# A change to a kernel

A Trainium2 kernel in Tile. Each change is traced through the code before it is run; then its result is given, and at the end why.

## The inputs

From the reference program:

~~~python
kernel_name = 'mk_gnn_ffn_d1_gnn_r16_c94e8f'
~~~

The reference program's inputs, by name, type and shape:

~~~text
x: float32 [3125, 768]
src: int32 [50000]
dst: int32 [50000]
L0_gnn_W1: float32 [768, 768]
L0_gnn_a_src1: float32 [8, 96]
L0_gnn_a_dst1: float32 [8, 96]
L0_gnn_b1: float32 [768]
L0_gnn_W2: float32 [768, 768]
L0_gnn_a_src2: float32 [1, 768]
L0_gnn_a_dst2: float32 [1, 768]
L0_gnn_b2: float32 [768]
L0_ffn_router_w: float32 [8, 768]
L0_ffn_probe_w: float32 [24, 768]
L0_ffn_router_emb: float32 [8, 24]
L0_ffn_fatigue: float32 [8]
L0_ffn_energy: float32 [8]
L0_ffn_w_fast1: float32 [8, 768, 192]
L0_ffn_w_slow1: float32 [8, 768, 192]
L0_ffn_h_fast1: float32 [8, 768, 192]
L0_ffn_m_gate1: float32 [8]
L0_ffn_b1: float32 [8, 192]
L0_ffn_w_fast2: float32 [8, 192, 768]
L0_ffn_w_slow2: float32 [8, 192, 768]
L0_ffn_h_fast2: float32 [8, 192, 768]
L0_ffn_m_gate2: float32 [8]
L0_ffn_b2: float32 [8, 768]
~~~

## The kernel

This version passes the check below. Parts that the changes do not touch are left out, as marked.

~~~python
import math
from contextlib import ExitStack
import numpy as np
import concourse.bass as bass
import concourse.tile as tile
from concourse import mybir
F32 = mybir.dt.float32
F16 = mybir.dt.float16
BF = mybir.dt.bfloat16
I32 = mybir.dt.int32
AF = mybir.ActivationFunctionType
OP = mybir.AluOpType
AX = mybir.AxisListType
PSUM = bass.MemoryType.PSUM
DRAM = bass.MemoryType.DRAM
N = 3125
C = 768
E = 50000
NT = 25
NP = NT * 128
NB = 49
ET = 9
EC = 391
EP = 51456
LO = [0, 0, 8, 16, 24, 32, 40, 40, 40]
WIN = 24
RW = 16 + 2 * C
GW = RW + 32
H1 = 8
# ... lines 30 to 37 stand in the diff
def constants():
    p = np.arange(128)
    c16 = np.zeros((128, 128 + 64 + ET * WIN + 128 + 128 + MT), np.float16)
    c16[:, :128] = np.eye(128)
    c16[:, 128:192] = np.arange(64)
    o = 192 + ET * WIN
    c16[:, 192:o] = (np.array(LO)[:, None] + np.arange(WIN)).reshape(-1)
    c16[:, o:o + 128] = p[:, None] < p[None, :]
    c16[:, o + 128:o + 256] = p
    c16[:, o + 256:] = np.arange(MT)
    c32 = np.zeros((128, 128 + 126 + 126 + 8 + 2 + MT + NT), np.float32)
    c32[:, :128] = np.eye(128)
    j = np.arange(126)
    c32[:, 128:254] = 64 * (j // ET)
    c32[:, 254:380] = np.array(LO)[j % ET]
    c32[:, 380:388] = np.arange(8)
    c32[:, 388] = 128 - p
    c32[:, 389] = p < N - 128 * (NT - 1)
    c32[:, 390:390 + MT] = np.arange(MT)
    c32[:, 390 + MT:] = 31 - np.arange(NT)
    return {"c16": c16, "c32": c32}
class K:
    pass
def build(tc, a, upto=99):
    nc = tc.nc
    V, A, T, G, SY = nc.vector, nc.scalar, nc.tensor, nc.gpsimd, nc.sync
    es = ExitStack()
    with es:
        per = es.enter_context(tc.tile_pool(name="per", bufs=1))
        dram = es.enter_context(tc.tile_pool(name="dram", bufs=1, space=DRAM))
        pstack = es.enter_context(ExitStack())
        gnn = pstack.enter_context(tc.tile_pool(name="gnn", bufs=1, side="right"))
        def dtile(name, shape, dt):
            if name in a:
                return a[name]
            return dram.tile(shape, dt, name=name)
        tab1 = dtile("tab1", [NP, RW // 2], I32)
        tab2 = dtile("tab2", [NP, RW // 2], I32)
        c16 = per.tile([128, 448 + ET * WIN + MT], F16)
        SY.dma_start(c16, a["c16"])
        c32 = per.tile([128, 390 + MT + NT], F32)
        SY.dma_start(c32, a["c32"])
        idh = c16[:, 0:128]
        iota64 = c16[:, 128:192]
        iwin = c16[:, 192:192 + ET * WIN].rearrange("p (t d) -> p t d", t=ET)
        o = 192 + ET * WIN
        tril = c16[:, o:o + 128]
        iota128 = c16[:, o + 128:o + 256]
        iota56h = c16[:, o + 256:]
        idf = c32[:, 0:128]
        iota8 = c32[:, 380:388]
        iota56 = c32[:, 390:390 + MT]
        NFL = 256
        flg = per.tile([128, 2, NFL], F32)
        V.memset(flg, 0.0)
        nflag = [0, 0]
        def flag(kind=0):
            nflag[kind] += 1
            return flg[:, kind, nflag[kind] - 1:nflag[kind]]
        idx = gnn.tile([128, NB * ET], I32)
        drel = gnn.tile([128, NB * ET], F16)
        alall = gnn.tile([128, NT, 16], F32)
        aldm = gnn.tile([128, NB, 2, 2, 16], F16)
        V.memset(aldm, 0.0)
        ones = per.tile([128, 128], F16)
        V.memset(ones, 1.0)
        w2h = gnn.tile([128, 6, C], F16)
        w2l = gnn.tile([128, 6, C], F16)
        v2 = gnn.tile([96, 8, 4], F16)
        rwh = gnn.tile([128, 6, 2, RR], F16)
        w1d = dram.tile([8, 128, W1W], F16, name="w1d")
        w2d = dram.tile([8, 97, W2W], F16, name="w2d")
        tab3 = dtile("tab3", [NP, C], I32)
        rt = per.tile([128, NT, RR], F32)
        rf = per.tile([128, 6, RR], F32)
        b1c = gnn.tile([96, H1], F32)
        SY.dma_start(b1c, a["b1"].rearrange("(h p) -> p h", h=H1))
        lnb = gnn.tile([128, 1], F32)
        V.memset(lnb, 14 * math.log(2.0))
        def rsqrt(out, var, t, scale, eps=1e-5):
# ... lines 118 to 211 left out
        with ExitStack() as p1:
# ... lines 213 to 263 left out
            def prep_w1(k):
# ... lines 265 to 267 left out
                for j in range(2):
                    tm = sb.tile([128, C], F32, name="tm")
                    (V, G)[j].tensor_tensor(tm, w1r[k], avec[:, j], op=OP.mult)
# ... lines 271 to 281 left out
            cnt = one.tile([128, NB + 1], F32)
            cnth = one.tile([128, NB + 1], F16)
            cjunk = one.tile([128, EC], F16)
            stf = one.tile([128, NB + 1], F32)
            sti = one.tile([128, NB + 1], I32)
# ... lines 287 to 291 left out
            def starts():
                V.tensor_copy(cnth, cnt)
                ps = pp.tile([128, NB + 1], F32, name="misc")
# ... lines 295 to 297 left out
                d = one.tile([128, NB], F32)
                V.tensor_tensor(d, stf[:, 1:], stf[:, :NB], op=OP.subtract)
# ... lines 300 to 353 left out
            def moe1(e):
# ... lines 355 to 357 left out
                G.tensor_tensor(r[0], r[0], r[2], op=OP.add)
# ... lines 359 to 363 left out
                SY.dma_start(w1d[e][:, 0:W1W - 192], o.rearrange("p k l c -> p (k l c)"))
            def moe2(e):
# ... lines 366 to 370 left out
                G.tensor_tensor(r[0][0:96], r[0][0:96], r[2][0:96], op=OP.add)
# ... lines 372 to 376 left out
                SY.dma_start(w2d[e], o.rearrange("p k l c -> p (k l c)"))
            def moe_bias():
# ... lines 379 to 385 left out
                G.memset(br, 0.0)
# ... lines 387 to 389 left out
                SY.dma_start(w1d.rearrange("e p c -> p e c")[:, :, W1W - 192:], br)
# ... lines 391 to 443 left out
            for i in range(NT):
# ... lines 445 to 453 left out
                if i < 7:
                    counts(7 * i, min(7 * i + 7, NB))
                if i == 7:
                    counts(NB, NB + 1)
# ... lines 458 to 462 left out
                if 10 <= i < 20:
                    for b in range(5 * (i - 10), min(NB, 5 * (i - 9))):
# ... lines 465 to 511 left out
        for j in range(3):
            g = big[:, j * ET * GW:(j + 1) * ET * GW].rearrange("p (t c) -> p t c", t=ET)
            G.memset(g[:, :, RW:], 0.0)
            GB.append(g)
        w2s = big[0:97, 0:8 * W2W].rearrange("p (e c) -> p e c", e=8)
        w1s = big[:, 8 * W2W:].rearrange("p (e c) -> p e c", e=8)
# ... lines 518 to 521 left out
        for j in range(2):
            r = mid.tile([128, 3, 2, H1], BF, name=f"rd{j}")
            V.memset(r, 0.0)
            RD.append(r)
        later = [[] for _ in range(5)]
        def layer(lp, pp, tab, H, aldm, smm, epi, bg=None, last=None):
# ... lines 528 to 531 left out
            def gather(b, t):
                G.indirect_dma_start(out=GB[b % 3][:, t, 0:RW].bitcast(I32), out_offset=None, in_=tab,
                                     in_offset=bass.IndirectOffsetOnAxis(ap=idx[:, ET * b + t:ET * b + t + 1], axis=0))
            def oh(b):
                OH[b] = lp.tile([128, ET + 1, 64], F16, name="oh", bufs=4)
                V.tensor_tensor(OH[b][:, :ET], iota64[:, None, :].to_broadcast([128, ET, 64]),
                                drel[:, ET * b:ET * b + ET, None].to_broadcast([128, ET, 64]), op=OP.is_equal)
                V.memset(OH[b][:, ET], 0.0)
            def tr(b):
                pt = pp.tile([128, 5, 128], F16, name="pt")
                for j in range(5):
                    T.transpose(pt[:, j, :], OH[b][:, 2 * j:2 * j + 2, :], idh)
                OT[b] = lp.tile([128, 5, 128], F16, name="oT", bufs=3)
                A.activation(OT[b], pt, AF.Copy)
            def ex(b):
                EE[b] = pp.tile([128, 512], F32, name="erz", bufs=2)
                e = EE[b][:, 0:10 * NCH].rearrange("p (j q n) -> p j (q n)", j=5, q=2)
                for j in range(5):
                    for hl in range(2):
                        T.matmul(e[:, j, :], OT[b][:, j, :], aldm[:, b, hl].rearrange("p q n -> p (q n)"),
                                 start=(hl == 0), stop=(hl == 1))
            def wt1(b):
                e = EE[b][:, 0:10 * NCH].rearrange("p (t n) -> p t n", n=NCH)[:, 0:ET]
                g = GB[b % 3][:, :, 0:2 * H].bitcast(F32)
                wk = AL[b] = K()
                u = lp.tile([128, ET, H], F32, name="u")
                V.tensor_tensor(u, e[:, :, 0:H], g, op=OP.add)
                V.scalar_tensor_tensor(u, u, 0.2, u, op0=OP.mult, op1=OP.max)
                V.tensor_tensor(u, u, e[:, :, H:], op=OP.subtract)
                wk.w = lp.tile([128, ET, H], F32, name="w")
                A.activation(wk.w, u, AF.Exp, bias=lnb, scale=2.0 ** -6)
                wk.mk = lp.tile([128, ET, WIN], mybir.dt.int16, name="mk")
                V.tensor_tensor(wk.mk, iwin, drel[:, ET * b:ET * b + ET, None].to_broadcast([128, ET, WIN]),
                                op=OP.is_equal)
                V.tensor_scalar(wk.w, wk.w, 2.0 ** 15, None, op0=OP.min)
                wk.h = lp.tile([128, 2, ET, H], F16, name="wh")
                A.activation(wk.h[:, 0], wk.w, AF.Copy)
                V.tensor_scalar(wk.mk, wk.mk, -1.0, None, op0=OP.mult)
                V.tensor_tensor(wk.h[:, 1], wk.w, wk.h[:, 0], op=OP.subtract)
            def zz(b):
                z = EE[b][:, 400:400 + H]
                wk = AL[b]
                for t in range(ET):
                    for hl in range(2):
                        T.matmul(z, OH[b][:, t:t + 2, :].rearrange("p t d -> p (t d)"), wk.h[:, hl, t, :],
                                 start=(t == 0 and hl == 0), stop=(t == ET - 1 and hl == 1))
            def wt2(b):
                z = EE[b][0:64, 400:400 + H]
                zc = lp.tile([64, H], F32, name="zc")
                V.tensor_scalar(zc, z, 1e-30, None, op0=OP.max)
                V.reciprocal(zc, zc)
                rd = RD[b % 2]
                rb = rd[0:64, :, 0, 0:H]
                V.tensor_copy(rb[:, 0], zc)
                V.tensor_tensor(zc, zc, rb[:, 0], op=OP.subtract)
                V.tensor_copy(rb[:, 1], zc)
                V.tensor_tensor(rb[:, 2], zc, rb[:, 1], op=OP.subtract)
                A.activation(rd[64:128, :, 1, 0:H], rb, AF.Copy)
            def rr(b):
                r = EE[b][:, 320:320 + 10 * H].rearrange("p (j q n) -> p j q n", j=5, q=2)
                for j in range(5):
                    for s in range(3):
                        T.matmul(r[:, j], OT[b][:, j, :], RD[b % 2][:, s, :, 0:H], start=(s == 0), stop=(s == 2))
            def wt3(b):
                r = EE[b][:, 320:320 + 10 * H].rearrange("p (t n) -> p t n", n=H)[:, 0:ET]
                wk = AL[b]
                wk.al = lp.tile([128, ET, H], F32, name="al")
                V.scalar_tensor_tensor(wk.al, wk.w, 2.0 ** 14, r, op0=OP.mult, op1=OP.mult)
                wk.ap = lp.tile([128, ET, 2, H, 2], F16, name="ap")
                A.activation(wk.ap[:, :, 0], wk.al[:, :, :, None].to_broadcast([128, ET, H, 2]), AF.Copy)
            def wt4(b):
                wk = AL[b]
                V.tensor_tensor(wk.ap[:, :, 1], wk.al[:, :, :, None].to_broadcast([128, ET, H, 2]), wk.ap[:, :, 0],
                                op=OP.subtract)
                S[b] = lp.tile([128, ET, 2, H, WIN], F16, name="S")
                V.tensor_tensor(
                    S[b].bitcast(I32).rearrange("p t l h d -> p t (l h) d"),
                    wk.mk.bitcast(I32)[:, :, None, :].to_broadcast([128, ET, 2 * H, WIN // 2]),
                    wk.ap.bitcast(I32).rearrange("p t l h d -> p t (l h) d").to_broadcast([128, ET, 2 * H, WIN // 2]),
                    op=OP.bitwise_and)
            with tc.manual_schedule():
                for b in range(3):
                    for t in range(ET):
                        gather(b, t)
# ... lines 616 to 621 stand in the diff
                    if on(1):
# ... lines 623 to 628 stand in the diff
                        for t in range(0, 4):
                            smm(it, t, S[it])
                            if on(3):
                                gather(it + 3, t)
                    some(2, 1)
                    if on(1):
                        zz(it + 1)
                    if on(3):
                        oh(it + 3)
                    some(0, 1)
                    some(2, 1)
                    if on(1):
                        wt2(it + 1)
                        rr(it + 1)
                    if on(0):
                        for t in range(4, ET):
                            smm(it, t, S[it])
                            if on(3):
                                gather(it + 3, t)
                    some(1, 1)
                    if on(1):
                        wt3(it + 1)
                        wt4(it + 1)
                    some(1, 4)
                    some(3, 3)
                    if on(2):
                        ex(it + 2)
                    if on(3):
# ... lines 657 to 663 stand in the diff
                    todo = [list(x) for x in later]
                    for x in later:
                        x.clear()
                    def step(n):
                        for f in todo[n]:
                            f()
                        steps[n]()
                    if on(1):
                        wt1(it + 1)
                    step(0)
                    if on(0):
                        for t in range(0, 4):
                            smm(it, t, S[it])
                            if on(3):
                                gather(it + 3, t)
                    if on(1):
                        zz(it + 1)
                    if on(0):
                        for t in range(4, 7):
                            smm(it, t, S[it])
                            if on(3):
                                gather(it + 3, t)
                    if on(3):
                        oh(it + 3)
                    if on(1):
                        wt2(it + 1)
                        rr(it + 1)
                    step(1)
                    if on(1):
                        wt3(it + 1)
                    if on(0):
                        for t in range(7, ET):
                            smm(it, t, S[it])
                            if on(3):
                                gather(it + 3, t)
                    step(2)
                    if on(1):
                        wt4(it + 1)
                    step(3)
                    if on(2):
                        ex(it + 2)
                    if on(3):
                        tr(it + 3)
                    step(4)
        al2 = mid.tile([128, NT, 2], F32)
        with ExitStack() as l1:
            lp = l1.enter_context(tc.tile_pool(name="l1", bufs=2))
            pp = l1.enter_context(tc.tile_pool(name="l1p", bufs=1, space=PSUM))
            Y, VH, VL = {}, {}, {}
            def smm1(b, t, S):
                if t == 0:
                    Y[b] = pp.tile([128, H1, 2, 64], F32, name="Y", bufs=2)
                y, g, lo = Y[b], GB[b % 3], LO[t]
                for h in range(H1):
                    c = 16 + D1 * h
                    T.matmul(y[:, h, :, lo:lo + WIN], g[:, t, c:c + 128], S[:, t, :, h, :],
                             start=(t == 0 and h % 4 == 0), stop=False, skip_group_check=True)
                    T.matmul(y[:, h, 0, lo:lo + WIN], g[:, t, c + C:c + C + 128], S[:, t, 0, h, :],
                             start=False, stop=(t == ET - 1), skip_group_check=True)
            def epi1(b):
                y = Y.pop(b)
                i, par = divmod(b, 2)
                q = K()
                def s0():
                    q.a = lp.tile([96, H1, 64], F32, name="ea")
                    for h in range(H1):
                        A.activation(q.a[:, h], y[0:96, h, 0], AF.Identity, bias=b1c[:, h:h + 1], scale=2.0 ** -20)
                def s1():
                    V.scalar_tensor_tensor(q.a, y[0:96, :, 1], 2.0 ** -20, q.a, op0=OP.mult, op1=OP.add)
                    q.e = lp.tile([96, H1, 64], F32, name="ee")
                    A.activation(q.e, q.a, AF.Exp)
                def s2():
                    V.tensor_scalar(q.a, q.a, 0.0, -1.0, op0=OP.max, op1=OP.add)
                def s3():
                    V.scalar_tensor_tensor(q.a, q.e, 1.0, q.a, op0=OP.min, op1=OP.add)
                    if par == 0:
                        VH[i] = lp.tile([96, H1, 128], F16, name="vh")
                        VL[i] = lp.tile([96, H1, 128], F16, name="vl")
                        if b == NB - 1:
                            V.memset(VH[i], 0.0)
# ... lines 744 to 748 left out
                def s4():
                    if par == 0 and b < NB - 1:
# ... lines 751 to 772 left out
                    later[1].append(lo)
                    later[3].append(fin)
                return [s0, s1, s2, s3, s4]
            layer(lp, pp, tab1, H1, aldm, smm1, epi1)
        def drive(gen, bg):
            def run():
                try:
                    bg[next(gen)].append(run)
# ... lines 781 to 784 left out
        for ph in range(2):
            m = (MA, MT - MA)[ph]
# ... lines 787 to 791 left out
            LS.append(q)
        def lists(one, bank, ph):
            n, m, L = (PA, NT)[ph], (MA, MT - MA)[ph], LS[ph]
# ... lines 795 to 822 left out
            while d < n + 1:
# ... lines 824 to 844 left out
            if ph == 0:
                V.tensor_scalar(rse, ts, -1.0, float(MA), op0=OP.mult, op1=OP.add)
# ... lines 847 to 898 left out
                                slt[:, n0:n0 + w, None].to_broadcast([128, w, m]), op=OP.is_equal)
                V.tensor_tensor(om[:, 0:w], oe[:, 0:w, None, :].to_broadcast([128, w, 4, m]),
                                vx[:, n0:n0 + w, :, None].to_broadcast([128, w, 4, m]), op=OP.mult)
                yield 2
                acc = bank()[:, 0:4 * m]
                for x in range(w):
                    T.matmul(acc, op_[:, x], om[:, x].rearrange("p a b -> p (a b)"), start=(x == 0), stop=(x == w - 1))
                yield 3
                af = ac.rearrange("p a b -> p (a b)")
                if n0 == 0:
                    V.tensor_copy(af, acc)
                else:
                    V.tensor_tensor(af, af, acc, op=OP.add)
            R = NP if ph else 128 * PA
            V.scalar_tensor_tensor(ac[:, 0], ac[:, 0], 128.0, ac[:, 1], op0=OP.mult, op1=OP.add)
            V.tensor_scalar(L.idm, ac[:, 0], -1.0, 4096.0, op0=OP.mult, op1=OP.add)
            V.tensor_scalar(ac[:, 0], ac[:, 0], float(4096 - R + 1), None, op0=OP.max)
            V.tensor_scalar(L.idg, ac[:, 0], -1.0, 4096.0, op0=OP.mult, op1=OP.add)
            V.tensor_tensor(L.gs, ac[:, 2], ac[:, 3], op=OP.add)
            V.tensor_scalar(L.gs, L.gs, 2.0 ** -24, None, op0=OP.mult)
        alm2 = mid.tile([128, NB, 2, 2, 2], F16)
        V.memset(alm2, 0.0)
        with ExitStack() as l2:
            one = l2.enter_context(tc.tile_pool(name="l2c", bufs=1))
            pp = l2.enter_context(tc.tile_pool(name="l2q", bufs=1, space=PSUM))
            mx = one.tile([128, 2], F32)
            M2 = one.tile([128, 2], F32)
            V.tensor_reduce(mx[:, 0:1], al2[:, :, 0], op=OP.max, axis=AX.X)
            V.tensor_reduce(mx[:, 1:2], al2[:, :, 0], op=OP.min, axis=AX.X)
            V.tensor_scalar(mx[:, 1:2], mx[:, 1:2], -1.0, None, op0=OP.mult)
            colmax(one, pp, M2, mx, 2)
            V.tensor_tensor(mx[:, 0:1], M2[:, 0:1], M2[:, 1:2], op=OP.add)
            V.tensor_scalar(flag(1), mx[:, 0:1], 64.0 * 11.0, None, op0=OP.is_gt)
            alm = one.tile([128, NT, 2], F32)
            almh = one.tile([128, 2, NT, 2], F16)
            V.tensor_copy(alm[:, :, 0], al2[:, :, 1])
            V.tensor_scalar(alm[:, :, 1], al2[:, :, 1], M2[:, 0:1], None, op0=OP.add)
            V.scalar_tensor_tensor(alm[:, :, 1], alm[:, :, 1], 0.2, alm[:, :, 1], op0=OP.mult, op1=OP.max)
            V.tensor_copy(almh[:, 0], alm)
            V.scalar_tensor_tensor(almh[:, 1], alm, 1.0, almh[:, 0], op0=OP.mult, op1=OP.subtract, accum_out=flag())
            for hl in range(2):
                for par in range(2):
                    for q in range(2):
                        nb = NT - par
                        (SY, A)[hl].dma_start(alm2[64 * q:64 * q + 64, par::2, hl, q, :],
                                              almh[64 * par:64 * par + 64, hl, 0:nb, :])
        out = a["out"]
        with ExitStack() as l2:
            lp = l2.enter_context(tc.tile_pool(name="l2", bufs=2))
            one = l2.enter_context(tc.tile_pool(name="l2d", bufs=1))
            pp = l2.enter_context(tc.tile_pool(name="l2p", bufs=1, space=PSUM))
            b2b = one.tile([128, C], F32)
            t = a["b2"]
            A.dma_start(b2b, bass.AP(tensor=t.tensor, offset=t.offset, ap=[[0, 128], [1, C]]))
            tn2 = one.tile([128, 3, 5], F32)
            mv2 = one.tile([128, NT, 2], F32)
            rs2 = one.tile([128, NT], F32)
            nm2 = one.tile([128, NT], F32)
            Y, YH, YL, XB = {}, {}, {}, {}
            def smm2(b, t, S):
                if t == 0:
                    Y[b] = pp.tile([128, 6, 64], F32, name="Y", bufs=2)
                y, g, lo = Y[b], GB[b % 3], LO[t]
                for k in range(6):
                    c = 16 + 128 * k
                    for j, (cc, hl) in enumerate(((c, 0), (c, 1), (c + C, 0))):
                        T.matmul(y[:, k, lo:lo + WIN], g[:, t, cc:cc + 128], S[:, t, hl, 0, :],
                                 start=(t == 0 and k == 0 and j == 0), stop=(t == ET - 1 and j == 2),
                                 skip_group_check=True)
            bg = [[], [], [], []]
            LG = 3
            Q = {}
            def pair(i):
                q = Q[i] = K()
                def w2mm(k0):
                    if k0 == 0:
                        q.ps = pp.tile([128, 1024], F32, name="X")
                    for k in range(k0, k0 + 3):
                        for j, (y, w) in enumerate(((YH[i], w2h), (YH[i], w2l), (YL[i], w2h))):
                            for n0, n1 in ((0, 512), (512, C)):
                                T.matmul(q.ps[:, n0:n1], y[:, k, :], w[:, k, n0:n1], start=(k == 0 and j == 0),
                                         stop=(k == 5 and j == 2))
                    if k0 == 3:
                        bg[1].append(x1)
                def x1():
                    q.x = lp.tile([128, C], F32, name="x1", bufs=LG + 2)
                    V.scalar_tensor_tensor(q.x, q.ps[:, 0:C], 2.0 ** -14, XB.pop(i), op0=OP.mult, op1=OP.add)
                    SY.dma_start(out[128 * i:128 * i + 128, :], q.x)
                    bg[1].append(stats)
                def stats():
                    st = lp.tile([128, 2, 6], F32, name="st")
                    V.bn_stats(st[:, 0], q.x[:, 0:384])
                    V.bn_stats(st[:, 1], q.x[:, 384:768])
                    V.bn_aggr(mv2[:, i], st)
                    if (i % LG == LG - 1 and i < 21) or i in (22, 23, 24):
                        g = i // LG * LG if i < 23 else i
                        rsqrt(rs2[:, g:i + 1], mv2[:, g:i + 1, 1], tn2, 16.0)
                        V.scalar_tensor_tensor(nm2[:, g:i + 1], mv2[:, g:i + 1, 0], -1.0, rs2[:, g:i + 1],
                                               op0=OP.mult, op1=OP.mult)
                        for j in range(g, i + 1):
                            bg[1].append(Q[j].ln)
                            bg[1].append(Q[j].lo)
                def ln():
                    q.n = lp.tile([128, C], F32, name="xn")
                    A.activation(q.n, q.x, AF.Identity, scale=rs2[:, i:i + 1], bias=nm2[:, i:i + 1])
                    q.t = lp.tile([128, 2 * C], F16, name="xr", bufs=3)
                    A.activation(q.t[:, 0:C], q.n, AF.Copy)
                def lo():
                    V.tensor_tensor(q.t[:, C:], q.n, q.t[:, 0:C], op=OP.subtract)
                    SY.dma_start(tab3[128 * i:128 * i + 128, :], q.t.bitcast(I32))
                    q.T = lp.tile([128, 12, 128], F16, name="xT")
                    bg[2].append(lambda: tr(0))
                    bg[2].append(lambda: tr(6))
                    bg[2].append(rtr)
                q.ln, q.lo = ln, lo
                def tr(k0):
                    pt = pp.tile([128, 6, 128], F16, name="pt")
                    for k in range(6):
                        T.transpose(pt[:, k, :], q.t[:, 128 * (k0 + k):128 * (k0 + k) + 128], idh)
                    A.activation(q.T[:, k0:k0 + 6], pt, AF.Copy)
                def rtr():
                    r = pp.tile([128, 512], F32, name="rt")
                    for k in range(6):
                        for j, (xl, hl) in enumerate(((0, 0), (0, 1), (6, 0))):
                            T.matmul(r[:, 0:RR], q.T[:, k + xl, :], rwh[:, k, hl], start=(k == 0 and j == 0),
                                     stop=(k == 5 and j == 2))
                    A.activation(rt[:, i], r[:, 0:RR], AF.Copy)
                    if i == PA - 1:
                        bg[3].append(drive(first(), bg))
                bg[0].append(lambda: w2mm(0))
                bg[0].append(lambda: w2mm(3))
            def epi2(b):
                y = Y.pop(b)
                i, par = divmod(b, 2)
                s = slice(64 * par, 64 * par + 64)
                if par == 0:
                    YH[i] = lp.tile([128, 6, 128], F16, name="yh")
                    YL[i] = lp.tile([128, 6, 128], F16, name="yl")
                    XB[i] = lp.tile([128, C], F32, name="xb")
                    SY.dma_start(XB[i], a["x"][128 * i:128 * i + 128, :])
                    if b == NB - 1:
                        V.memset(YH[i], 0.0)
                        V.memset(YL[i], 0.0)
                A.activation(YH[i][:, :, s], y, AF.Copy, scale=2.0 ** -14)
                def lo():
                    V.scalar_tensor_tensor(YL[i][:, :, s], y, 2.0 ** -14, YH[i][:, :, s], op0=OP.mult,
                                           op1=OP.subtract, accum_out=flag())
                    if par == 0:
                        bg[1].append(lambda: V.tensor_tensor(XB[i], XB[i], b2b, op=OP.add))
                    if par == 1 or b == NB - 1:
                        pair(i)
                bg[1].insert(0, lo)
            q3 = one.tile([128, NT, 24], F32)
            tn3 = one.tile([128, 3, NT], F32)
            gn = route_const(mid, tn3, q3)
            def first():
                yield from route_part(one, rt, gn, tn3, q3, roh, rgt, 0, PA)
                yield from lists(one, lambda: pp.tile([128, 512], F32, name="rt"), 0)
# ... lines 1057 to 1065 stand in the diff
        if "d_al2" in a:
            SY.dma_start(a["d_al2"], al2)
            SY.dma_start(a["d_flg2"], flg.rearrange("p a b -> p (a b)"))
        if upto == 2:
            return
        if upto == 3:
            return
        pstack.close()
        with ExitStack() as m:
            one = m.enter_context(tc.tile_pool(name="moc", bufs=1))
            sb = m.enter_context(tc.tile_pool(name="mo", bufs=2))
            pp = m.enter_context(tc.tile_pool(name="mop", bufs=1, space=PSUM))
            on16 = one.tile([128, 128], F16)
            G.memset(on16, 0.0)
            G.memset(on16[0:1], 16.0)
            G.memset(on16[32:33], 16.0)
            HT, S1 = [], []
            for j in range(2):
                h = one.tile([97, 2, 2, 128], F16, name=f"HT{j}")
                G.memset(h, 0.0)
                G.memset(h[96:97, 0, 0], 64.0)
                HT.append(h)
            for j in range(3):
                h = one.tile([128, W1W + 32], F16, name=f"S1{j}")
                G.memset(h[:, W1W:], 0.0)
                S1.append(h)
            yp = pp.tile([128, 2, C], F32, name="yp")
            q3 = one.tile([128, NT, 24], F32)
            tn3 = one.tile([128, 3, NT], F32)
            XG, S2, XT2 = {}, {}, {}
            def lst(t):
                return (LS[0], t, 128 * PA) if t < MA else (LS[1], t - MA, NP)
            def gather(t):
                L, u, R = lst(t)
                XG[t] = sb.tile([128, 2 * C], F16, name="xg", bufs=7)
                G.indirect_dma_start(out=XG[t].bitcast(I32), out_offset=None, in_=tab3[0:R],
                                     in_offset=bass.IndirectOffsetOnAxis(ap=L.idg[:, u:u + 1], axis=0))
            def stage(t):
                L, u, R = lst(t)
                S2[t] = sb.tile([97, W2W], F16, name="s2", bufs=4)
                r = V.value_load(L.ei[0:1, u:u + 1], min_val=0, max_val=7)
                V.tensor_copy(S1[t % 3][:, 0:W1W], w1s[:, bass.ds(r, 1), :].rearrange("p a b -> p (a b)"))
                V.tensor_copy(S2[t], w2s[:, bass.ds(r, 1), :].rearrange("p a b -> p (a b)"))
            def tr(t):
                pt = pp.tile([128, 16, 128], F16, name="pt")
                xg = XG.pop(t)
                for k in range(12):
                    T.transpose(pt[:, k + (2 if k > 5 else 0), :], xg[:, 128 * k:128 * k + 128], idh)
                XT2[t] = sb.tile([128, 12, 128], F16, name="xT")
                A.activation(XT2[t][:, 0:6], pt[:, 0:6], AF.Copy)
                A.activation(XT2[t][:, 6:12], pt[:, 8:14], AF.Copy)
            def mm1(t):
                hp = pp.tile([128, 2, 256], F32, name="hp", bufs=2)
                s1, xT = S1[t % 3], XT2.pop(t)
                for c in range(2):
                    for k in range(6):
                        for j, (hl, xl) in enumerate(((0, 0), (0, 6), (1, 0))):
                            o = (2 * k + hl) * 192 + 96 * c
                            T.matmul(hp[:, c, 0:128], s1[:, o:o + 128], xT[:, k + xl, :], start=(k == 0 and j == 0),
                                     stop=False)
                    o = 12 * 192 + 96 * c
                    T.matmul(hp[:, c, 0:128], s1[:, o:o + 128], on16, start=False, stop=True)
                rl = sb.tile([96, 2, 128], F32, name="rl")
                A.activation(rl, hp[0:96, :, 0:128], AF.Relu, scale=2.0 ** -9)
                hq = sb.tile([96, 2, 128], F32, name="hq")
                V.tensor_tensor(hq, rl, rl, op=OP.mult)
                ht = HT[t % 2]
                A.activation(ht[0:96, 0], hq, AF.Copy)
                V.scalar_tensor_tensor(ht[0:96, 1], hq, 1.0, ht[0:96, 0], op0=OP.mult, op1=OP.subtract,
                                       accum_out=flag()[0:96])
            def mm2(t):
                L, u, R = lst(t)
                y, ht, s2 = yp[:, t % 2], HT[t % 2], S2.pop(t)
                cs = ((0, 512), (512, C)) if t % 2 == 0 else ((0, 256), (256, C))
                for c in range(2):
                    for j, (hl, wl) in enumerate(((0, 0), (0, 1), (1, 0))):
                        for n0, n1 in cs:
                            o = (2 * c + wl) * C
                            T.matmul(y[:, n0:n1], ht[:, hl, c, :], s2[:, o + n0:o + n1], start=(c == 0 and j == 0),
                                     stop=(c == 1 and j == 2))
                ys = sb.tile([128, C], F32, name="ys", bufs=4)
                A.activation(ys, y, AF.Copy, scale=L.gs[:, u:u + 1])
                G.indirect_dma_start(out=out[0:R], out_offset=bass.IndirectOffsetOnAxis(ap=L.idm[:, u:u + 1], axis=0),
                                     in_=ys, in_offset=None, compute_op=OP.add, bounds_check=R - 1, oob_is_err=False)
            def second():
                yield from route_part(one, rt, gn, tn3, q3, roh, rgt, PA, NT)
                yield from lists(one, lambda: pp.tile([128, 512], F32, name="rt"), 1)
            with tc.manual_schedule():
                bg = [[], [], [], []]
                bg[3].append(drive(second(), bg))
                for t in range(-6, MT):
                    on = lambda d: 0 <= t + d < MT
                    def more(n):
                        for _ in range(n):
                            for k in (2, 3):
                                if bg[k]:
                                    bg[k].pop(0)()
                                    break
                    if on(6):
                        if t + 6 == MA:
# ... lines 1166 to 1198 left out
def slow(tc, a, dram, c16, c32, rf, route, rsqrt):
    nc = tc.nc
    V, A, T, G, SY = nc.vector, nc.scalar, nc.tensor, nc.gpsimd, nc.sync
# ... lines 1202 to 1263 left out
    def gat(H, bias, last):
        D = C // H
        with ExitStack() as m:
# ... lines 1267 to 1274 left out
            with tc.For_i(0, NT, 1) as b:
# ... lines 1276 to 1278 left out
                with tc.For_i(0, EC, 1) as t:
# ... lines 1280 to 1288 left out
                    G.indirect_dma_start(out=g, out_offset=None, in_=sh,
                                         in_offset=bass.IndirectOffsetOnAxis(ap=ix[:, 0], axis=0))
                    dd = sb.tile([128, 8], F32, name="dd")
                    G.indirect_dma_start(out=dd, out_offset=None, in_=sd,
# ... lines 1293 to 1468 left out
~~~

## The check

Each version is built for the chip and then run in the instruction-level simulator with its race detector on. The run must end, and the outputs must be finite and agree with the reference within bounds. A version can fail by a data race, a semaphore race, a deadlock, NaN or inf, wrong values, a read of memory that it has not written, or a refusal by the build. The simulator fills memory that was never written with NaN and refuses most reads of bytes that still belong to an earlier tile. Tile gives a tile its slot at its first write; tiles of one tag take their slots in the order in which the code first writes them, while other ready work may be reordered; a deadlock over slots is found when the kernel is built. The race detector takes semaphore waits and drains, with what follows from them, as order. Queue order serves between TensorE's matmuls and transposes, except in the row-tile case below; on another engine it does not order a compute instruction's write after an earlier compute instruction's read, whatever the distance. It also counts as data races, when nothing orders them, two engines on one PSUM bank and 32-partition quadrant, reads included; two matmuls from different row tiles of one tiling mode into one bank and quadrant; and two Pool instructions in which different Q7 cores both read or both write the same 16 partitions, the cores being counted from each operand's start partition. A wait on an engine's compute instruction covers its earlier compute instructions. Most reads of SBUF or PSUM bytes last written under another tensor's name are refused, padding included.

## Change 1, to the kernel above

~~~diff
--- before.py
+++ after.py
@@ -30,8 +30,8 @@
 D1 = 96
 CAP = ET * 128
 MT = 56
-PA = 16
-MA = 25
+PA = 15
+MA = -(-(256 * PA - 8 * 127) // 128)
 W1W = 6 * 2 * 192 + 192
 W2W = 4 * C
 RR = 41
@@ -616,6 +616,10 @@
                 for it in range(-3, NB + 2 if bg else -3):
                     on = lambda d: 0 <= it + d < NB
                     def some(k, n):
+                        if it in (NB - 2, NB - 1):
+                            if k != 1:
+                                return
+                            n = 1
                         while bg[k] and n > 0:
                             bg[k].pop(0)()
                             n -= 1
@@ -623,6 +627,9 @@
                         wt1(it + 1)
                     if it == NB:
                         last()
+                        while bg[0] or bg[1]:
+                            some(0, 2)
+                            some(1, 1)
                     if on(-1):
                         epi(it - 1)
                     if on(0):
@@ -657,7 +664,8 @@
                         tr(it + 3)
                 while bg and any(bg):
                     for k in range(4):
-                        some(k, 1)
+                        if bg[k]:
+                            bg[k].pop(0)()
                 for it in range(-3, -3 if bg else NB + 4):
                     on = lambda d: 0 <= it + d < NB
                     steps = epi(it - 1) if on(-1) else [lambda: None] * 5
@@ -1057,9 +1065,9 @@
             def last():
                 for e, w in [(0, 1), (5, 2), (6, 2), (7, 2)] + [(e, 1) for e in range(1, 8)] + [(e, 2) for e in range(5)]:
                     if w == 1:
-                        A.dma_start(w1s[:, e], w1d[e])
+                        G.dma_start(w1s[:, e], w1d[e])
                     else:
-                        A.dma_start(w2s[:, e], w2d[e])
+                        G.dma_start(w2s[:, e], w2d[e])
             layer(lp, pp, tab2, 1, alm2, smm2, epi2, bg, last)
         if "d_rt" in a:
             SY.dma_start(a["d_rt"], rt)
~~~

### Trace

**Step 1. The hunks.**
- Hunk 1: `PA` 16 to 15, `MA` 25 to a formula. It touches the split of routing and lists (`n`, `m`, `R`, `LS`), the iotas, `acc` in tag "rt", and the MoE order.
- Hunk 2: `some` gets a filter at `it` 47 and 48, because `NB` is 49. It touches queues `bg[0..3]`, hence tags "X", "x1", "xn", "xr", "xT", "pt", "rt".
- Hunk 3: at `it == NB`, after `last()`, a loop drains `bg[0]` and `bg[1]`.
- Hunk 4: the tail drain pops directly instead of through `some`.
- Hunk 5: the loads of `w1s` and `w2s` move from the A queue to the G queue.

**Step 2. MA.** 256·15 − 8·127 = 2824, and 2824/128 rounds up to 23. Phase 0 has 3840 entries over 8 experts. Each expert loses at most 127 entries to an incomplete tile, so at least 23 full tiles exist. The old numbers give 3080/128, which rounds up to 25, so the formula reproduces the passing constant. Phase 1 gets m = 33. The overall bound is (6250 + 1016)/128 = 56.8, so at most 56 tiles, and 56 − 23 = 33 holds them.

**Step 3. Shapes with m = 33.** `acc = bank()[:, 0:4 * m]` is 132 columns of a 512-column bank. `R` becomes 1920, and `4096 - R + 1` = 2177 clamps `idg` to at most 1919, inside `tab3[0:R]`. In `while d < n + 1`, if d doubles, phase 0 makes one pass less (16 against 17). The body is left out, so nothing is claimed about it.

**Step 4. G loads.** `G.dma_start(w1s[:, e], w1d[e])` moves F16 to F16 from DRAM to SBUF, which SWDGE allows. Does it overwrite gathered rows of `big` still in use? The last `smm` is emitted at `it` 48, `last()` comes at 49, and Tile tracks the write after read on `big`. That suspicion closes.

**Step 5. Last iterations, queues 0 and 1.** `epi(it - 1)` puts `lo` at the front of `bg[1]`. `some(1, 1)` pops it, and for odd b it calls `pair(i)`. So pair i is made at `it` = 2i+2, `w2mm(0)` runs at 2i+3, and `w2mm(3)` at 2i+4, with x1 and stats behind it. A routing generator can hold at most one further entry in the queues; leave it out at first.
- `it` 44: `w2mm(3)` of pair 20. The five pops are lo(43), x1(20), stats(20), ln18, lo18. Since 20 % 3 == 2, stats(20) queued ln and lo for 18, 19 and 20.
- `it` 45: pops lo(44), ln19, lo19, ln20, lo20. The addition to XB[22] stays.
- `it` 46: `w2mm(3)` of pair 21, then lo(45), which makes pair 22, then the addition, x1(21) and stats(21). stats(21) queues no ln, because 21 is neither below 21 nor in (22, 23, 24).
- `it` 47: only `k == 1` passes, one pop per call, two calls: lo(46) and the addition to XB[23].
- `it` 48: lo(47) makes pair 23. `bg[0]` now holds four functions, two each for pairs 22 and 23.

**Step 6. Queue 2 over the same trips.** Each `lo` of a pair adds tr(0), tr(6), rtr. Normal trips pop two, before the `some(1, ...)` calls. The group 15 to 17 is emptied by `it` 43.
- End of 44: three entries, for pair 18.
- 45: two popped (tr(0), tr(6) of 18), six added, seven left.
- 46: rtr of 18 and tr(0) of 19 popped, five left: tr(6) and rtr of 19, then tr(0), tr(6), rtr of 20.
- 47 and 48: `if k != 1: return` leaves all five.

A routing entry in `bg[2]` could only lengthen this backlog.

**Step 7. The loop at 49.** Is tag "X", one buffer, reused before its reader is emitted? With `bg[1]` empty the first trip emits both `w2mm` of 22, then x1(22), so pair 23 follows correctly. With a routing entry in front, x1(22) would be missed. That is not shown.

Continuing with the empty case: stats(22) sits first and x1(23) behind it. stats(22) has i = 22, so g = 21, and it appends ln21, lo21, ln22, lo22. x1(23) appends stats(23), which appends ln23 and lo23. The condition `while bg[0] or bg[1]` keeps the loop going through all of them, while nothing in it calls `some(2, ...)`.

**Step 8. Tag "xr".** `q.t = lp.tile([128, 2 * C], F16, name="xr", bufs=3)` is first written in `ln` by A and read by the transposes of `tr`. On entry the live tiles are 19 (tr(6) still to be emitted) and 20 (both transposes still to be emitted). 18 is finished.
- ln21 takes the slot of 18.
- ln22 needs the slot of 19, whose last transposes are emitted only after the loop.
- ln23 needs the slot of 20, whose transposes are later still.

Could the engines resolve this, since TensorE is a separate queue? For 19 they might: its transposes write "pt", whose previous content A has already copied out. ln22 could then proceed when PE reaches them.

For 20 they cannot. "pt" has one buffer in `pp`, so tr(0) of 20 needs `A.activation(q.T[:, k0:k0 + 6], pt, AF.Copy)` of tr(6) for 19. That activation stands on A after ln23 under `tc.manual_schedule()`. The Trainium skill's PSUM page says the ScalarE queue is strict FIFO. ln23 waits for transposes of 20, they wait for the copy of 19's "pt", and the copy stands behind ln23. The cycle is closed.

**Step 9. Does a routing entry rescue it?** It can delay single pops of `bg[1]`, but the loop ends only with `bg[1]` empty, so ln23 is still emitted inside it, and `bg[2]` is never served there.

**Step 10. Remaining places.** "yh" has two buffers: YH[24] is written at 49 after the loop has emitted the reads of YH[22]. "x1" has five buffers, and tile 18, whose slot x1(23) needs, was last read at 44. The tail drain of hunk 4 guards each pop with `if bg[k]`; it comes too late to serve the "xr" readers.

**Step 11. Weighing.** The constants and the G loads hold up. The drain loop at `it` 49 emits three `ln` while five entries of `bg[2]` are held back, and three "xr" slots plus the single "pt" form a wait cycle on every schedule. A possible early reuse of "X" would be the same kind of failure. The forecast is a deadlock over slots, found at the build.

Verdict before the run: it deadlocks (chance of passing: 4 in 100).

### Result

The version deadlocked.

~~~text
DeadlockException: Deadlock detected!
Tile xr_33427 (needed by I-33428, InstActivation from kernel.py::1013) is waiting for a slot of tag 'xr' (without tag= or offset=, a tile's tag is its name) of pool 'l2' (bufs=3); all of that tag's slots are held by xr_32525, xr_33395, xr_33402.
If the tiles on a line above must be live at the same time, raise bufs= for their tag or give some of them another tag.
  line 1473, in kernel: with tile.TileContext(nc) as tc:
~~~

## Trying a fix

Step 8 found this: xr_33427 is the tile of ln23, and the three slots are held by xr_32525 (pair 20), xr_33395 (21) and xr_33402 (22). The loop at `it == NB` must emit the `bg[2]` readers between its `ln` calls, and `bg[3]` with them for routing's "rt" bank.

~~~diff
--- before.py
+++ after.py
@@ -631,4 +631,6 @@
                             some(0, 2)
                             some(1, 1)
+                            some(2, 3)
+                            some(3, 3)
                     if on(-1):
                         epi(it - 1)
~~~

Two trips empty the five waiting entries, and each later `lo` is followed at once by its two `tr`, so every "xr" slot has its readers emitted before reuse. "X" keeps its order. A routing entry writing "rt" precedes a `tr(0)`, so three pops stop short of the next `rtr`, and `some(3, 3)` likely emits its reader. Left-out yields and MoE code sized by the new `MA` remain the risk. Chance of passing: 76 in 100.

The patched version passed the check.

The run confirms that serving `bg[2]` and `bg[3]` inside the loop clears the deadlock; the patched version was not run on a chip. The patch cures the fault for the check. It gives up holding queues 2 and 3 back through the drain at `it == NB`; the filter at 47 and 48 stays. That the loop "must" serve `bg[3]` is not shown. "`X` keeps its order" leaves step 7's doubt open.

## Why change 1 failed

Step 8 and the try have the cause. The deciding rule, that a tile waits for a released slot of its tag, is in the message; that A executes in order is on the Trainium skill's PSUM page, as step 8 cites. Before the change, `some(2, 1)` also popped at `it` 47 and 48, and every trip of the loops that emitted `ln` calls also served `bg[2]`.

On a chip. The build stops while the instructions are being ordered, so no program exists and nothing reaches a chip.

The trace in hindsight. Steps 5 to 8 decided it, and they hold: five entries left in `bg[2]`, three `ln` in the loop, three slots. Step 7's doubt stays open: with a routing entry ahead of x1(22), the next trip would emit `w2mm(0)` of 23 before x1(22). The patched version still calls `some(0, 2)` before `some(1, 1)`, so its pass shows only that no such deadlock arose in this build. Step 11 goes too far where it calls such a reuse the same kind of failure: a write emitted before the reader of its slot is no cycle by itself, as `ln22` got the slot of 19, whose last transposes are emitted only after the loop. Step 3 left the body of the `while d` loop unread and rested nothing on it.

To carry over. When a change filters or drains some of several work queues that feed each other, count the entries left in the unserved queue and compare the tiles whose readers they hold with the `bufs` of the tag that the drained queue writes. Where the slots run short, ask whether those readers wait for work that stands behind the waiting write on its own engine: if so, under `tc.manual_schedule()`, the cycle is closed.
